# A change to a kernel

A Trainium2 kernel in raw Bass. Each change is traced through the code before it is run; then its result is given, and at the end why.

## The inputs

From the reference program:

~~~python
kernel_name = 'mk_perceiver_d1_seqx_r2_2c8477'
~~~

The reference program's inputs, by name, type and shape:

~~~text
x: float32 [1, 512, 512]
ctx_1024: float32 [1, 8192, 512]
L0_xattn_w_sim: float32 [1536]
L0_xattn_b_sim: float32 [1]
L0_xattn_W_qv: float32 [2048, 512]
L0_xattn_b_qv: float32 [512]
L0_attn_Wq: float32 [512, 1024]
L0_attn_bq: float32 [1024]
L0_attn_Wk: float32 [512, 256]
L0_attn_bk: float32 [256]
L0_attn_Wv: float32 [512, 256]
L0_attn_bv: float32 [256]
L0_attn_Wo: float32 [1024, 512]
L0_attn_bo: float32 [512]
L0_ffn_gate_w: float32 [512, 8]
L0_ffn_sh_gate: float32 [512, 1024]
L0_ffn_sh_up: float32 [512, 1024]
L0_ffn_sh_down: float32 [1024, 512]
L0_ffn_rt_gate: float32 [8, 512, 1024]
L0_ffn_rt_up: float32 [8, 512, 1024]
L0_ffn_rt_down: float32 [8, 1024, 512]
~~~

## The kernel

This version passes the check below. Parts that the changes do not touch are left out, as marked.

~~~python
from contextlib import ExitStack
import numpy as np
import concourse.bass as bass
from concourse import mybir
F32 = mybir.dt.float32
F32R = mybir.dt.float32r
I32 = mybir.dt.int32
ALU = mybir.AluOpType
ACT = mybir.ActivationFunctionType
AX = mybir.AxisListType.X
P = 128
N = 512
D = 512
NT = N // P
DC = D // P
CTX = 8192
CB = 512
JT = CB // P
BLOCKS = CTX // CB
UNITS = BLOCKS * NT
STEP = 2 * NT
HEADS, KV, HD = 16, 4, 64
QT = HEADS * HD // P
INNER = 1024
IC = INNER // P
E = 8
EPS = 1e-5
# ... lines 28 to 40 stand in the diff
    c = np.zeros((P, C_ALL), np.float32)
    i = np.arange(P)
    c[i, C_IDENT + i] = 1.0
    first = i % HD < HD // 2
    c[i[first] + HD // 2, C_ROT + i[first]] = -1.0
    c[i[~first] - HD // 2, C_ROT + i[~first]] = 1.0
    c[:, C_MASK:C_MASK + P] = np.where(i[None, :] > i[:, None], HIDDEN, 0.0)
    c[:, C_TRI:C_TRI + P] = i[:, None] < i[None, :]
    c[:, C_ONES:C_ONES + P] = 1.0
    c[:, C_IOTA:C_IOTA + P] = i[None, :]
    freq = np.float32(1.0) / np.float32(10000.0) ** (np.arange(0, HD, 2, dtype=np.float32) / np.float32(HD))
    angle = np.arange(N, dtype=np.float32)[None, :] * freq[i % (HD // 2)][:, None]
    c[:, C_COS:C_COS + N] = np.cos(angle)
    c[:, C_SIN:C_SIN + N] = np.sin(angle)
    c[:, C_PREF:C_PREF + E] = E - np.arange(E)[None, :]
    c[:, C_EPS] = EPS
    return c
class Memory:
    def __init__(self, nc, ctx):
        base = (nc.sbuf_base + 31) // 32 * 32
# ... lines 61 to 63 left out
        self.ps = ctx.enter_context(nc.psum_tensor("banks", [P, 8, 512], F32))
        self.x = at("x_res", 0, [P, NT, D])
        self.h = at("h_norm", 8, [P, NT, D])
        self.hT = at("hT", 16, [P, DC, N])
# ... lines 68 to 75 left out
        self.wT = small("wT", [P, ROWS])
# ... lines 77 to 81 left out
        self.negm = small("neg_max", [P, 2, NT])
        self.mx = small("block_max", [P, 2 * NT])
        self.alpha = small("alpha", [P, 2 * NT])
        self.rowsum = small("row_sum", [P, 2 * NT])
        self.den = small("denominator", [P, NT])
        self.rden = small("inv_denominator", [P, NT])
        self.bsim = small("b_sim", [P, 1])
# ... lines 89 to 95 left out
        self.gw = small("gate_w", [P, DC, E])
# ... lines 97 to 101 left out
        self.score = small("score", [P, NT])
# ... lines 103 to 107 left out
        self.bqv = at("b_qv_all", 198, [P, D])
        self.bo = at("b_o_all", 200, [P, D])
        self.bv = at("b_v_all", 202, [P, KV * HD])
        self.rows = at("rows", 203, [ROWS, P])
        self.w1all = at("w1_all", 203.5, [P, D])
# ... lines 113 to 116 left out
        self.gh = at("g_hi", 24, [P, DC, N], F32R)
        self.gl = at("g_lo", 32, [P, DC, N], F32R)
        self.raw = [at(f"ctx_raw{s}", 50 + 8 * s, [P, JT, D]) for s in range(2)]
# ... lines 120 to 131 left out
        self.w23, self.w23h, self.w23l = weight("w_qv23", 150, [P, 2, DC, D])
        self.w1, self.w1h, self.w1l = weight("w_qv1", 182, [P, DC, D], 82)
        self.w4 = at("w_qv4", 190, [P, DC, D])
# ... lines 135 to 184 left out
    def const(self, col, n=1, rows=P):
        return self.c[0:rows, col:col + n]
class Norm:
    def __init__(self, m, sem, tag, whole, parts, banks):
        self.m, self.whole, self.parts, self.banks = m, whole, parts, banks
# ... lines 190 to 195 left out
        self.hT = sem(f"{tag}_hT")
# ... lines 197 to 199 left out
    def vector_normalize(self, dve, t):
        m = self.m
        dve.bn_stats(m.stats[:, t, :], m.x[:, t, :]).then_inc(self.stats, 1)
        dve.wait_ge(self.stats, t + 1)
        dve.bn_aggr(m.mv[:, t, :], m.stats[:, t, :]).then_inc(self.var, 1)
        dve.wait_ge(self.sd, t + 1)
        dve.reciprocal(m.rstd[:, t:t + 1], m.sd[:, t:t + 1]).then_inc(self.rstd, 1)
        dve.wait_ge(self.rstd, t + 1)
        dve.tensor_scalar(m.h[:, t, :], m.x[:, t, :], m.mv[:, t, 0:1], m.rstd[:, t:t + 1],
                          ALU.subtract, ALU.mult).then_inc(self.h, 1)
    def vector_lo(self, dve, t):
        m, tok = self.m, slice(t * P, (t + 1) * P)
        dve.wait_ge(self.hT, t + 1)
        dve.tensor_tensor(m.hTl[:, :, tok], self.turned_tile(t), m.hTh[:, :, tok].bitcast(F32),
                          ALU.subtract).then_inc(self.hTl, 1)
    def scalar_root(self, act, t):
        m = self.m
        act.wait_ge(self.var, t + 1)
        act.activation(m.sd[:, t:t + 1], m.mv[:, t, 1:2], ACT.Sqrt, bias=m.const(C_EPS)).then_inc(self.sd, 1)
    def scalar_keep(self, act, t):
        m = self.m
        act.wait_ge(self.turned, t + 1)
        for dst in [m.hT] * self.whole + [m.hTh] * self.parts:
            last = act.activation(dst[:, :, t * P:(t + 1) * P], self.turned_tile(t), ACT.Copy)
        last.then_inc(self.hT, 1)
    def scalar(self, act):
        self.scalar_root(act, 0)
        for t in range(NT):
            if t + 1 < NT:
                self.scalar_root(act, t + 1)
            self.scalar_keep(act, t)
# ... lines 231 to 236 stand in the diff
        last.then_inc(self.turned, 1)
def product(pe, out, lhs, rhs, first, last):
    pe.matmul(out, lhs[0], rhs[0], start=first, stop=False)
    pe.matmul(out, lhs[0], rhs[1], start=False, stop=False)
    return pe.matmul(out, lhs[1], rhs[0], start=False, stop=last)
# ... lines 242 to 311 stand in the diff
    alpha_made, exp_made = sem("alpha_made"), sem("exp_made")
# ... lines 313 to 318 stand in the diff
    ident = m.const(C_IDENT, P)
    loops = UNITS // STEP
    def loaded(eng, base, n):
        slot, use = n // JT % 2, n // JT // 2 + 1
        eng.wait_ge(s.ctx_loaded[slot], base * 2 + 16 * use)
    def turns(eng, unit, prologue):
        prologue()
# ... lines 326 to 329 left out
                unit(base, k, False)
        for k in range(STEP):
            unit(UNITS - STEP, k, True)
    with nc.Block() as block:
        @block.sync
        def _(sp):
            def load(base, block_index, slot, k):
# ... lines 337 to 344 stand in the diff
        @block.gpsimd
        def _(pool):
            zeros = m.const(C_ZERO).to_broadcast([P, D])
            def split(base, n):
                slot = n // JT % 2
                loaded(pool, base, n)
                need(pool, attended, base, n // JT * JT - JT)
                raw, hi, lo = m.raw[slot][:, n % JT, :], m.nh[slot][:, n % JT, :], m.nl[slot][:, n % JT, :]
                pool.tensor_tensor(hi, raw, zeros, ALU.add).then_inc(n_hi, 1)
                need(pool, n_hi, base, n + 1)
                pool.tensor_tensor(lo, raw, hi.bitcast(F32), ALU.subtract).then_inc(n_lo, 1)
            def split_weights(part, c):
                raw, hi, lo = m.w23[:, part, c, :], m.w23h[:, part, c, :], m.w23l[:, part, c, :]
                n = part * DC + c
                pool.tensor_tensor(hi, raw, zeros, ALU.add).then_inc(w23_hi, 1)
                pool.wait_ge(w23_hi, n + 1)
                pool.tensor_tensor(lo, raw, hi.bitcast(F32), ALU.subtract)
            def unit(base, k, last):
                if not last or k + AHEAD_N < STEP:
                    split(base, k + AHEAD_N)
                if last:
                    if k == 0:
# ... lines 367 to 372 stand in the diff
        @block.tensor
        def _(pe):
            def turn_ctx(base, n):
                slot, bank = n // JT % 2, CT_BANK + n % 2
                loaded(pe, base, n)
                need(pe, ct_lo, base, n - 1)
                for c in range(DC):
                    last = pe.transpose(ps[:, bank, c * P:(c + 1) * P], m.raw[slot][:, n % JT, c * P:(c + 1) * P], ident)
                last.then_inc(ct_turned, 1)
# ... lines 382 to 387 stand in the diff
                    pe.matmul(ps[:, bank, :], m.gh[:, c, tok], m.th[slot][:, c, :], start=c == 0, stop=False)
                    pe.matmul(ps[:, bank, :], m.gh[:, c, tok], m.tl[slot][:, c, :], start=False, stop=False)
                    last = pe.matmul(ps[:, bank, :], m.gl[:, c, tok], m.th[slot][:, c, :], start=False, stop=c == DC - 1)
                last.then_inc(scored, 1)
            def turn_probs(base, u):
                need(pe, exp_made, base, u + 1)
                need(pe, pt_lo, base, u - 1)
                for j in range(JT):
                    last = pe.transpose(ps[:, PT_BANK + u % 2, j * P:(j + 1) * P], m.p[u % 2][:, j * P:(j + 1) * P], ident)
                last.then_inc(pt_turned, 1)
            def attend(base, u):
                slot, bank, b = u // NT % 2, O_BANK + u % 2, u % 2
                need(pe, pt_lo, base, u + 1)
                need(pe, n_lo, base, u // NT * JT + JT)
                need(pe, merged, base, u - 1)
                for j in range(JT):
                    col = slice(j * P, (j + 1) * P)
                    pe.matmul(ps[:, bank, :], m.pth[b][:, col], m.nh[slot][:, j, :], start=j == 0, stop=False)
                    pe.matmul(ps[:, bank, :], m.pth[b][:, col], m.nl[slot][:, j, :], start=False, stop=False)
                    last = pe.matmul(ps[:, bank, :], m.ptl[b][:, col], m.nh[slot][:, j, :], start=False, stop=j == JT - 1)
                last.then_inc(attended, 1)
            def unit(base, k, last):
                if not last or k < STEP - 1:
                    turn_probs(base, k)
                if last and k == STEP - 2:
                    turn_probs(base, k + 1)
                if not last or k + AHEAD_CT < STEP:
                    turn_ctx(base, k + AHEAD_CT)
                if not last or k + AHEAD_S < STEP:
# ... lines 417 to 427 stand in the diff
            def ctx_hi(base, n):
                need(act, ct_turned, base, n + 1)
                need(act, scored, base, n // JT * NT - NT)
                act.activation(m.th[n // JT % 2][:, :, n % JT * P:(n % JT + 1) * P],
                               ps[:, CT_BANK + n % 2, :].rearrange("p (c n) -> p c n", c=DC),
                               ACT.Copy).then_inc(ct_hi, 1)
            def exps(base, v):
                i, new, b = v % NT, v // NT % 2, v % STEP
                need(act, negm_made, base, v + 1)
                act.activation(m.alpha[:, b:b + 1], m.negm[:, 1 - new, i:i + 1], ACT.Exp, scale=-1.0,
                               bias=m.negm[:, new, i:i + 1]).then_inc(alpha_made, 1)
                need(act, pt_turned, base, v - 1)
                act.activation(m.p[v % 2][:, :], ps[:, S_BANK + v % 2, :], ACT.Exp, bias=m.negm[:, new, i:i + 1],
                               accum_out=m.rowsum[:, b:b + 1]).then_inc(exp_made, 1)
            def probs_hi(base, u):
                need(act, pt_turned, base, u + 1)
                need(act, attended, base, u - 1)
                act.activation(m.pth[u % 2][:, :], ps[:, PT_BANK + u % 2, :], ACT.Copy).then_inc(pt_hi, 1)
            def unit(base, k, last):
                probs_hi(base, k)
                if not last or k + AHEAD_CT < STEP:
                    ctx_hi(base, k + AHEAD_CT)
# ... lines 450 to 457 stand in the diff
        @block.vector
        def _(dve):
            def ctx_lo(base, n):
                slot, col = n // JT % 2, slice(n % JT * P, (n % JT + 1) * P)
                need(dve, ct_hi, base, n + 1)
                dve.tensor_tensor(m.tl[slot][:, :, col], ps[:, CT_BANK + n % 2, :].rearrange("p (c n) -> p c n", c=DC),
                                  m.th[slot][:, :, col].bitcast(F32), ALU.subtract).then_inc(ct_lo, 1)
            def maxes(base, v):
                i, new, b = v % NT, v // NT % 2, v % STEP
                need(dve, scored, base, v + 1)
                dve.tensor_reduce(m.mx[:, b:b + 1], ps[:, S_BANK + v % 2, :], AX, ALU.max).then_inc(maxed, 1)
                need(dve, maxed, base, v + 1)
                dve.scalar_tensor_tensor(m.negm[:, new, i:i + 1], m.mx[:, b:b + 1], -1.0, m.negm[:, 1 - new, i:i + 1],
                                         ALU.mult, ALU.min).then_inc(negm_made, 1)
            def probs_lo(base, u):
                need(dve, pt_hi, base, u + 1)
                dve.tensor_tensor(m.ptl[u % 2][:, :], ps[:, PT_BANK + u % 2, :], m.pth[u % 2][:, :].bitcast(F32),
                                  ALU.subtract).then_inc(pt_lo, 1)
            def merge(base, u):
                i, b = u % NT, u % STEP
# ... lines 478 to 485 stand in the diff
            def unit(base, k, last):
                probs_lo(base, k)
                if not isinstance(base, int) or base + k > 0:
                    merge(base, k - 1) if k else merge(base, -1)
                if not last or k + AHEAD_CT < STEP:
# ... lines 491 to 504 stand in the diff
                    dve.tensor_tensor_reduce(out=m.junk[:, :], in0=m.h[:, t, :], in1=m.w1all[:, :], scale=1.0, scalar=0.0,
                                             op0=ALU.mult, op1=ALU.add, accum_out=m.e1[:, t:t + 1]).then_inc(e1_made, 1)
            turns(dve, unit, prologue)
            token_sums()
            merge(UNITS - STEP, STEP - 1)
def cross_output(nc, m, d, sem, s):
    ln = Norm(m, sem, "ln1", False, True, [5, 6, 7, 0])
# ... lines 512 to 520 left out
    ps = m.ps
    out_bank = ln.banks
# ... lines 523 to 525 left out
    with nc.Block() as block:
        @block.sync
        def _(sp):
            sp.dma_start(m.wkv[:, 0, :, :], d["Wk"].rearrange("(c p) n -> p c n", p=P)).then_inc(wkv_loaded, 16)
            sp.dma_start(m.wkv[:, 1, :, :], d["Wv"].rearrange("(c p) n -> p c n", p=P)).then_inc(wkv_loaded, 16)
            sp.dma_start(m.wq[:, :, :], d["Wq"].rearrange("(c p) n -> p c n", p=P)).then_inc(wq_loaded, 16)
        @block.tensor
        def _(pe):
# ... lines 534 to 543 left out
            def feed(t, lhs, rhs, start, stop):
                tok = slice(t * P, (t + 1) * P)
# ... lines 546 to 569 left out
        def _(act):
            for c in range(DC):
                act.activation(m.hTh[:, c, :], m.hT[:, c, :], ACT.Copy).then_inc(enc_hi, 1)
            for t in range(NT):
                act.wait_ge(hq_turned, t + 1)
                act.activation(m.hqTh[:, :, t * P:(t + 1) * P], turned_tile(t), ACT.Copy).then_inc(hqT_hi, 1)
# ... lines 576 to 578 left out
            for t in range(NT):
                act.wait_ge(eh_whole, t + 1)
                act.activation(m.ehTh[:, :, t * P:(t + 1) * P], m.ehT[:, :, t * P:(t + 1) * P], ACT.Copy).then_inc(eh_hi, 1)
            act.wait_ge(wkv_loaded, 32)
            for k in range(2):
                act.activation(m.wkvh[:, k, :, :], m.wkv[:, k, :, :], ACT.Copy).then_inc(wkv_hi, 1)
            for c in range(DC):
                act.wait_ge(w14, c + 1)
                act.activation(m.w1h[:, c, :], m.w1[:, c, :], ACT.Copy).then_inc(w14_hi, 1)
            act.wait_ge(wq_loaded, 16)
            for c in range(DC):
                act.activation(m.wqh[:, c, :], m.wq[:, c, :], ACT.Copy).then_inc(wq_hi, 1)
            ln.scalar(act)
        @block.gpsimd
        def _(pool):
            for c in range(DC):
                pool.wait_ge(enc_hi, c + 1)
                pool.tensor_tensor(m.hTl[:, c, :], m.hT[:, c, :], m.hTh[:, c, :].bitcast(F32), ALU.subtract).then_inc(enc_lo, 1)
            pool.wait_ge(s.bias_loaded, 96)
            for t in range(NT):
                pool.tensor_tensor(m.x[:, t, :], m.x[:, t, :], m.bqv[:, :], ALU.add).then_inc(xb, 1)
            for k in range(2):
                pool.wait_ge(wkv_hi, k + 1)
                pool.tensor_tensor(m.wkvl[:, k, :, :], m.wkv[:, k, :, :], m.wkvh[:, k, :, :].bitcast(F32), ALU.subtract)
            for c in range(DC):
                pool.wait_ge(wq_hi, c + 1)
                pool.tensor_tensor(m.wql[:, c, :], m.wq[:, c, :], m.wqh[:, c, :].bitcast(F32), ALU.subtract)
        @block.vector
        def _(dve):
            dve.scalar_tensor_tensor(m.mcol[:, :], m.negm[:, 1, :], -1.0, m.e1[:, :], ALU.mult, ALU.add).then_inc(mcol0, 1)
            dve.reciprocal(m.rden[:, :], m.den[:, :]).then_inc(rden, 1)
            dve.wait_ge(mcol0, 1)
            dve.wait_ge(s.bias_loaded, 96)
            dve.tensor_scalar(m.mcol[:, :], m.mcol[:, :], m.bsim[:, 0:1], None, ALU.add).then_inc(mcol, 1)
            dve.wait_ge(rden, 1)
            for t in range(NT):
                dve.tensor_scalar(m.o[:, t, :], m.o[:, t, :], m.rden[:, t:t + 1], None, ALU.mult).then_inc(hq, 1)
# ... lines 616 to 618 left out
            dve.tensor_scalar(m.r1[:, 1:2], m.r1[:, 0:1], -1.0, None, ALU.mult).then_inc(rmax, 1)
            for t in range(NT):
                tok = slice(t * P, (t + 1) * P)
                dve.wait_ge(hqT_hi, t + 1)
                dve.tensor_tensor(m.hqTl[:, :, tok], turned_tile(t), m.hqTh[:, :, tok].bitcast(F32), ALU.subtract).then_inc(hqT_lo, 1)
            for t in range(NT):
                tok = slice(t * P, (t + 1) * P)
                dve.tensor_tensor(m.ehT[:, :, tok], m.hT[:, :, tok], turned_tile(t), ALU.mult).then_inc(eh_whole, 1)
            for t in range(NT):
                tok = slice(t * P, (t + 1) * P)
                dve.wait_ge(eh_hi, t + 1)
                dve.tensor_tensor(m.ehTl[:, :, tok], m.ehT[:, :, tok], m.ehTh[:, :, tok].bitcast(F32), ALU.subtract).then_inc(eh_lo, 1)
            dve.wait_ge(rexp, 1)
            dve.reciprocal(m.r1[:, 3:4], m.r1[:, 2:3]).then_inc(rinv, 1)
            for c in range(DC):
                if c:
                    dve.wait_ge(hc_sum, c)
                dve.tensor_tensor_reduce(out=m.junk[:, :], in0=m.hT[:, c, :], in1=m.mrow[:, :], scale=1.0, scalar=0.0,
                                         op0=ALU.mult, op1=ALU.add, accum_out=m.hc[:, c:c + 1]).then_inc(hc_sum, 1)
            dve.wait_ge(hc_sum, DC)
            dve.wait_ge(rinv, 1)
            dve.tensor_scalar(m.hc[:, :], m.hc[:, :], m.r1[:, 3:4], None, ALU.mult).then_inc(hc, 1)
            dve.wait_ge(hc, 1)
            dve.wait_ge(s.w14_loaded, 32)
            for c in range(DC):
                dve.scalar_tensor_tensor(m.w1[:, c, :], m.w4[:, c, :], m.hc[:, c:c + 1], m.w1[:, c, :],
                                         ALU.mult, ALU.add).then_inc(w14, 1)
            for c in range(DC):
                dve.wait_ge(w14_hi, c + 1)
                dve.tensor_tensor(m.w1l[:, c, :], m.w1[:, c, :], m.w1h[:, c, :].bitcast(F32), ALU.subtract).then_inc(w14_lo, 1)
            for t in range(NT):
                dve.wait_ge(fed, t + 1)
                dve.wait_ge(xb, t + 1)
                dve.tensor_tensor(m.x[:, t, :], m.x[:, t, :], ps[:, out_bank[t], :], ALU.add).then_inc(x1, 1)
# ... lines 653 to 657 left out
class Pieces:
    SLOTS = 6
# ... lines 660 to 685 left out
    def scalar_hi(self, act, n):
        raw, hi = self.raw_loaded(act, n)
        act.activation(hi[:, :, :], raw[:, :, :], ACT.Copy).then_inc(self.hi_made[n % self.SLOTS], 4)
    def vector_hi(self, dve, n):
        raw, hi = self.raw_loaded(dve, n)
        dve.tensor_copy(hi[:, :, :], raw[:, :, :]).then_inc(self.hi_made[n % self.SLOTS], 4)
    def pool_hi(self, pool, n, zeros):
        raw, hi = self.raw_loaded(pool, n)
        for c in range(4):
            pool.tensor_tensor(hi[:, c, :], raw[:, c, :], zeros, ALU.add).then_inc(self.hi_made[n % self.SLOTS], 1)
    def lo(self, eng, n):
        raw, hi, lo = self.m.piece[n % self.SLOTS]
        eng.wait_ge(self.hi_made[n % self.SLOTS], 4 * (n // self.SLOTS + 1))
        eng.tensor_tensor(lo[:, :, :], raw[:, :, :], hi[:, :, :].bitcast(F32),
                          ALU.subtract).then_inc(self.lo_made[n % self.SLOTS], 1)
    def wait(self, pe, n):
        raw, hi, lo = self.m.piece[n % self.SLOTS]
        pe.wait_ge(self.lo_made[n % self.SLOTS], n // self.SLOTS + 1)
        return hi, lo
def self_attention(nc, m, d, sem, s):
    ln = Norm(m, sem, "ln2", True, True, [4, 5, 6, 7])
# ... lines 707 to 719 left out
    ps = m.ps
# ... lines 721 to 724 left out
        return sum(n for _, _, n in units[:u + 1])
    def outputs_through(t):
        return sum(unit[0] <= t for unit in units)
    def head_place(u, k):
        t, _, n = units[u]
# ... lines 730 to 734 left out
    with nc.Block() as block:
        @block.sync
        def _(sp):
            sp.dma_start(m.wo[:, :, :], d["Wo"].rearrange("(c p) n -> p c n", p=P)).then_inc(wo_loaded, 16)
            sp.wait_ge(projected, len(tiles))
            sp.wait_ge(v_ps, NT)
            for n in (1, 2, 3):
                pieces.load(sp, n)
            sp.wait_ge(split_done, len(tiles))
            pieces.load(sp, 0)
            sp.wait_ge(scored, AU)
            for n in (4, 5):
                pieces.load(sp, n)
        @block.gpsimd
        def _(pool):
# ... lines 750 to 771 left out
        def _(pe):
# ... lines 773 to 780 left out
            def score(u):
                t, first, n = units[u]
                pe.wait_ge(split_done, 2 + (first + n) // 2)
                if u >= 2:
                    pe.wait_ge(exped, exps_through(u - 2))
                elif u:
                    pe.wait_ge(biased_hi, len(tiles))
                for k in range(n):
                    i, col = head_place(u, k)
                    g, bank = (first + k) // (HEADS // KV), u % 2 * 2 + i
                    q, w = m.q2[:, first + k, t * P:(t + 1) * P], (t + 1) * P
                    pe.matmul(ps[:, bank, col:col + w], q, m.k2h[:, g, 0:w], start=True, stop=False)
                    last = pe.matmul(ps[:, bank, col:col + w], q, m.k2l[:, g, 0:w], start=False, stop=True)
                last.then_inc(scored, 1)
            for j, (kind, c) in enumerate(tiles):
# ... lines 796 to 804 left out
                if 1 <= j <= NT:
# ... lines 806 to 808 left out
                    for dc in range(DC):
                        tok = slice(t * P, (t + 1) * P)
# ... lines 811 to 817 left out
            def turn(u):
                t, _, n = units[u]
# ... lines 820 to 880 left out
        def _(act):
# ... lines 882 to 907 left out
            def exps(u):
                t, _, n = units[u]
# ... lines 910 to 950 left out
        def _(dve):
# ... lines 952 to 978 left out
            def maxes(u):
                (t, _, n), bank, slot = units[u], u % 2 * 2, u % 4
                w = (t + 1) * P
                scores = ps[:, bank:bank + 2, 0:n // 2 * w].rearrange("p b (h w) -> p b h w", w=w)
                dve.wait_ge(scored, u + 1)
                mask = m.const(C_MASK, P).unsqueeze(1).unsqueeze(1).to_broadcast([P, 2, n // 2, P])
                dve.tensor_tensor(scores[:, :, :, t * P:w], scores[:, :, :, t * P:w], mask, ALU.add).then_inc(masked, 1)
                dve.wait_ge(masked, u + 1)
                if u >= 4:
                    dve.wait_ge(exped, exps_through(u - 4))
                    dve.wait_ge(bias_made, u - 3)
                dve.tensor_reduce(m.amx[:, slot, 0:n].rearrange("p (b h) -> p b h", b=2), scores, AX, ALU.max).then_inc(maxed, 1)
                dve.wait_ge(maxed, u + 1)
                dve.tensor_scalar(m.anb[:, slot, 0:n], m.amx[:, slot, 0:n], -ATT_SCALE, None, ALU.mult).then_inc(bias_made, 1)
# ... lines 993 to 1049 left out
def feed_forward(nc, m, d, sem, s):
    lgT_ps, lgT, lg_ps, lg, top, eq, cand, first, onehot, th, score, rank_ps, own, rank, cnt, over, over_i = (
        sem(x) for x in ("lgT_summed", "lgT_made", "lg_turned", "lg_made", "top_made", "eq_made", "cand_made",
                         "first_made", "onehot_made", "tanh_made", "score_made", "rank_summed", "own_rank_made",
                         "rank_made", "counts_made", "over_made", "over_int_made"))
# ... lines 1055 to 1067 left out
    ps = m.ps
    ident = m.const(C_IDENT, P)
    HALF = INNER // 2
    with nc.Block() as block:
        @block.sync
        def _(sp):
            for n in range(pieces.SLOTS, count):
                before = n - pieces.SLOTS
                e, name, half = pieces.order[before]
                if before % 2 == 0:
                    sp.wait_ge(first_used, before // 2 + 1)
                elif e == pieces.SHARED:
                    sp.wait_ge(sh_out if name == "down" else sh_in, 4 * (half + 1) if name == "up" else NT)
                elif name == "up":
                    sp.wait_ge(gu, 2 * e + half + 1)
                else:
                    sp.wait_ge(y_ps, e + 1)
                pieces.load(sp, n)
        @block.gpsimd
        def _(pool):
            zeros = m.const(C_ZERO).to_broadcast([P, DC, P])
            def split_tokens(e):
                own = m.xg[e // 4][:, :, e % 4 * P:(e % 4 + 1) * P]
                pool.wait_ge(xg, DC * (e // 4 + 1))
                if e >= 2:
                    pool.wait_ge(gu, 2 * (e - 1))
                pool.tensor_tensor(m.xgh[e % 2][:, :, :], own, zeros, ALU.add).then_inc(xg_hi, 1)
                pool.wait_ge(xg_hi, e + 1)
                pool.tensor_tensor(m.xgl[e % 2][:, :, :], own, m.xgh[e % 2][:, :, :].bitcast(F32),
                                   ALU.subtract).then_inc(xg_lo, 1)
            for n in range(pieces.SLOTS, count):
                if n == 2 * pieces.SLOTS - 1:
                    split_tokens(0)
                    split_tokens(1)
                if n % BY_POOL == BY_POOL - 1:
                    pieces.lo(pool, n)
                for e in range(2, E):
                    if n == pieces.number(e - 1, "gate", 0) + 4:
                        split_tokens(e)
        @block.tensor
        def _(pe):
# ... lines 1109 to 1165 left out
            for half in range(2):
                n = pieces.number(pieces.SHARED, "down", half)
                hi, lo = pieces.wait(pe, n)
                for t in range(NT):
                    tok = slice(t * P, (t + 1) * P)
# ... lines 1171 to 1253 left out
        def _(act):
# ... lines 1255 to 1319 left out
        def _(dve):
            def shared_act(k):
                dve.wait_ge(sh_sil, k + 1)
                own = m.sil[k % 2][:, :]
                dve.tensor_tensor(own, own, ps[:, 2 + k % 2, :], ALU.mult).then_inc(sh_act, 1)
# ... lines 1325 to 1327 left out
                dve.tensor_tensor(m.sactl[:, k, :], own, m.sacth[:, k, :].bitcast(F32), ALU.subtract).then_inc(sh_lo, 1)
            dve.wait_ge(lg_ps, 1)
            dve.tensor_copy(m.lg[:, :, :], ps[:, 5, 0:NT * E].rearrange("p (t e) -> p t e", t=NT)).then_inc(lg, 1)
# ... lines 1331 to 1336 left out
            dve.tensor_tensor(m.tmp8[:, :, :], m.eq[:, :, :], m.const(C_PREF, E).unsqueeze(1).to_broadcast(wide), ALU.mult).then_inc(cand, 1)
# ... lines 1338 to 1344 left out
            dve.tensor_scalar(m.score[:, :], m.score[:, :], 0.5, 0.5, ALU.mult, ALU.add).then_inc(score, 1)
            dve.wait_ge(score, 1)
            for t in range(NT):
                dve.tensor_scalar(m.h[:, t, :], m.h[:, t, :], m.score[:, t:t + 1], None, ALU.mult).then_inc(xs, 1)
# ... lines 1349 to 1352 left out
            dve.tensor_tensor(m.tmp8[:, :, :], ps[:, 6, 0:NT * E].rearrange("p (t e) -> p t e", t=NT), m.onehot[:, 0:NT, :], ALU.mult).then_inc(own, 1)
            dve.tensor_reduce(m.over[:, :], ps[:, 6, NT * E:(NT + 1) * E], AX, ALU.max).then_inc(cnt, 1)
            dve.wait_ge(own, 1)
            dve.tensor_reduce(m.rank[:, :], m.tmp8[:, :, :], AX, ALU.add).then_inc(rank, 1)
            dve.wait_ge(cnt, 1)
            dve.tensor_scalar(m.over[:, :], m.over[:, :], -float(P), 0.0, ALU.add, ALU.max).then_inc(over, 1)
# ... lines 1359 to 1366 left out
            def select(half):
# ... lines 1368 to 1370 left out
                for t in range(NT):
                    for q in range(4):
                        dve.tensor_scalar(m.sel[:, t, q, :], m.const(C_IOTA, P), m.rank[:, t:t + 1],
                                          m.onehot[:, t, 4 * half + q:4 * half + q + 1], ALU.is_equal, ALU.mult).then_inc(sel, 1)
# ... lines 1375 to 1386 left out
            for t in range(NT):
                dve.wait_ge(xs_hi, t + 1)
                dve.tensor_tensor(m.xsl[:, t, :], m.h[:, t, :], m.xsh[:, t, :].bitcast(F32), ALU.subtract).then_inc(xs_lo, 1)
            split(8, 10)
            for t in range(NT):
                dve.wait_ge(sh_out, t + 1)
                dve.tensor_tensor(m.x[:, t, :], m.x[:, t, :], ps[:, 4 + t, :], ALU.add).then_inc(x3, 1)
            split(10, 12)
            def act_of(n):
# ... lines 1396 to 1398 left out
                dve.tensor_tensor(a, a, ps[:, 2 * half + 1, :], ALU.mult).then_inc(act_made, 1)
            def lo_of_act(n):
# ... lines 1401 to 1403 left out
                dve.tensor_tensor(m.actTl[e % 2][:, own], ps[:, 4, :], m.actTh[e % 2][:, own].bitcast(F32),
                                  ALU.subtract).then_inc(actT_lo, 1)
            def lo_of_y(e):
                dve.wait_ge(y_hi, e + 1)
                dve.tensor_tensor(m.yl[:, e % 4, :], ps[:, 5, :], m.yh[:, e % 4, :].bitcast(F32), ALU.subtract).then_inc(y_lo, 1)
            def add_back(half):
                for t in range(NT):
# ... lines 1411 to 1414 left out
                    dve.tensor_tensor(m.x[:, t, :], m.x[:, t, :], ps[:, bank, :], ALU.add).then_inc(added, 1)
# ... lines 1416 to 1439 left out
def overflow(nc, m, d, sem):
# ... lines 1441 to 1443 left out
    ps = m.ps
# ... lines 1445 to 1451 left out
    with nc.Block() as block:
        @block.gpsimd
        def _(pool):
            pool.memset(m.over[:, :], 0.0).then_inc(added, 1)
        @block.sync
        def _(sp):
            def body(tile, e, n):
                sp.wait_ge(added, n * NT + 1)
                for w, name in ((m.wg, "rt_gate"), (m.wu, "rt_up"), (m.wd, "rt_down")):
                    sp.dma_start(w[:, :, :], d[name][e].rearrange("(c p) n -> p c n", p=P)).then_inc(loaded, 16)
            rounds(sp, body)
        @block.tensor
        def _(pe):
# ... lines 1465 to 1500 left out
        def _(act):
            act.activation(m.xsh[:, :, :], m.h[:, :, :], ACT.Copy).then_inc(xs_hi, 1)
            def body(tile, e, n):
                act.wait_ge(selT_ps, n + 1)
                act.activation(m.oselT[:, :], ps[:, 0, :], ACT.Copy).then_inc(selT, 1)
                act.wait_ge(xg_ps, n + 1)
                act.activation(m.oxg[:, :, :], ps[:, 1, :].rearrange("p (c n) -> p c n", c=DC), ACT.Copy).then_inc(xg, 1)
                for half in range(2):
                    act.wait_ge(gu, n * 2 + half + 1)
                    act.activation(m.oact[:, half * HALF:(half + 1) * HALF], ps[:, 2 + 2 * half, :], ACT.Silu).then_inc(sil, 1)
                act.wait_ge(a_ps, n + 1)
                act.activation(m.oactT[:, :], ps[:, 6:8, :], ACT.Copy).then_inc(actT, 1)
                act.wait_ge(y_ps, n + 1)
                act.activation(m.oyh[:, :], ps[:, 0, :], ACT.Copy).then_inc(y_hi, 1)
            rounds(act, body)
        @block.vector
        def _(dve):
            dve.tensor_scalar(m.rank[:, :], m.rank[:, :], -float(P), None, ALU.add).then_inc(moved, 1)
            dve.wait_ge(xs_hi, 1)
            dve.tensor_tensor(m.xsl[:, :, :], m.h[:, :, :], m.xsh[:, :, :].bitcast(F32), ALU.subtract).then_inc(xs_lo, 1)
            def body(tile, e, n):
                dve.wait_ge(added, n * NT + 1)
                dve.wait_ge(moved, tile + 1)
                for t in range(NT):
                    dve.tensor_scalar(m.osel[:, t, :], m.const(C_IOTA, P), m.rank[:, t:t + 1], m.onehot[:, t, bass.ds(e, 1)],
                                      ALU.is_equal, ALU.mult).then_inc(sel, 1)
                for half in range(2):
                    dve.wait_ge(sil, n * 2 + half + 1)
                    a = m.oact[:, half * HALF:(half + 1) * HALF]
                    dve.tensor_tensor(a, a, ps[:, 3 + 2 * half, :], ALU.mult).then_inc(act_made, 1)
                dve.wait_ge(y_hi, n + 1)
                dve.tensor_tensor(m.oyl[:, :], ps[:, 0, :], m.oyh[:, :].bitcast(F32), ALU.subtract).then_inc(y_lo, 1)
                dve.wait_ge(put, n + 1)
                for t in range(NT):
                    dve.tensor_tensor(m.x[:, t, :], m.x[:, t, :], ps[:, 2 + t, :], ALU.add).then_inc(added, 1)
            with dve.Fori(0, ROUNDS) as tile:
                with dve.Fori(0, E) as e:
                    body(tile, e, tile * E + e)
                dve.wait_ge(sel, (tile + 1) * E * NT)
                dve.tensor_scalar(m.rank[:, :], m.rank[:, :], -float(P), None, ALU.add).then_inc(moved, 1)
def store(nc, m, out, stored):
    with nc.Block() as block:
        @block.sync
        def _(sp):
            sp.dma_start(out.rearrange("o (t p) d -> p (o t) d", p=P), m.x[:, :, :]).then_inc(stored, 16)
            sp.wait_ge(stored, 16)
class Signals:
    pass
def perceiver_block(nc, d, out, phases=6):
    with ExitStack() as ctx:
        m = Memory(nc, ctx)
        s = Signals()
        made = []
        def sem(name):
# ... lines 1555 to 1563 stand in the diff
            made.clear()
        if phases > 2:
            self_attention(nc, m, d, sem, s)
        if phases > 3:
            feed_forward(nc, m, d, sem, s)
        if phases > 4:
            beyond = nc.values_load(m.over_i[0:1, 0:1], min_val=0, max_val=N,
# ... lines 1571 to 1576 left out
_NAMES = {"x": "x", "ctx_1024": "ctx", "L0_xattn_w_sim": "w_sim", "L0_xattn_b_sim": "b_sim", "L0_xattn_W_qv": "W_qv",
          "L0_xattn_b_qv": "b_qv", "L0_attn_Wq": "Wq", "L0_attn_bq": "bq", "L0_attn_Wk": "Wk", "L0_attn_bk": "bk",
          "L0_attn_Wv": "Wv", "L0_attn_bv": "bv", "L0_attn_Wo": "Wo", "L0_attn_bo": "bo", "L0_ffn_gate_w": "gate_w",
          "L0_ffn_sh_gate": "sh_gate", "L0_ffn_sh_up": "sh_up", "L0_ffn_sh_down": "sh_down",
          "L0_ffn_rt_gate": "rt_gate", "L0_ffn_rt_up": "rt_up", "L0_ffn_rt_down": "rt_down"}
def kernel(**inputs):
# ... lines 1583 to 1586 left out
    arrays["consts"] = constants()
# ... lines 1588 to 1593 left out
~~~

## The check

Each version is built for the chip and then run in the instruction-level simulator with its race detector on. The run must end, and the outputs must be finite and agree with the reference within bounds. A version can fail by a data race, a semaphore race, a deadlock, NaN or inf, wrong values, a read of memory that it has not written, or a refusal by the build. The simulator fills memory that was never written with NaN and refuses most reads of bytes that still belong to an earlier tile.

## Change 1, to the kernel above

~~~diff
--- before.py
+++ after.py
@@ -28,13 +28,13 @@
 FAR = 3e38
 HIDDEN = -1e30
 ATT_SCALE = HD ** -0.5
-C_IDENT, C_ROT, C_MASK, C_TRI, C_ONES, C_IOTA = (k * P for k in range(6))
-C_COS = 6 * P
+C_IDENT, C_EPS, C_ZERO = 0, P, P + 1
+C_HEAD = P + 2
+C_ROT, C_MASK, C_TRI, C_ONES, C_IOTA = (C_HEAD + k * P for k in range(5))
+C_COS = C_HEAD + 5 * P
 C_SIN = C_COS + N
 C_PREF = C_SIN + N
-C_EPS = C_PREF + E
-C_ZERO = C_EPS + 1
-C_ALL = C_ZERO + 1
+C_ALL = C_PREF + E
 R_W1, R_W2, R_W3, R_BQ, R_BK = 0, DC, 2 * DC, 3 * DC, 3 * DC + QT
 ROWS = R_BK + 2
 def constants():
@@ -231,6 +231,8 @@
     def tensor(self, pe, t):
         m = self.m
         pe.wait_ge(self.h, t + 1)
+        if self.banks[t] in self.banks[:t]:
+            pe.wait_ge(self.hT, t - 1)
         for c in range(DC):
             last = pe.transpose(m.ps[:, self.banks[t], c * P:(c + 1) * P], m.h[:, t, c * P:(c + 1) * P],
                                 m.const(C_IDENT, P))
@@ -242,70 +244,7 @@
 def need(eng, sem, base, n):
     if not isinstance(base, int) or base + n > 0:
         eng.wait_ge(sem, base + n)
-def setup(nc, m, d, sem, s):
-    ln = Norm(m, sem, "ln0", True, False, [0, 1, 2, 3])
-    s_consts, s_x, s_rows, s_bias = sem("consts_loaded"), sem("x_loaded"), sem("rows_loaded"), sem("bias_loaded")
-    rows_turned, wT_ready, g_whole, g_hi = sem("rows_turned"), sem("wT_ready"), sem("g_whole_made"), sem("g_hi_made")
-    g_lo = sem("g_lo_made")
-    s.ctx_loaded = [sem(f"ctx_loaded{k}") for k in range(2)]
-    s.w23_loaded, s.w14_loaded = sem("w23_loaded"), sem("w14_loaded")
-    s.bias_loaded = s_bias
-    s.ctx = d["ctx"].rearrange("o (b p t) d -> (o b) p t d", p=P, t=JT)
-    with nc.Block() as block:
-        @block.sync
-        def _(sp):
-            sp.dma_start(m.x[:, :, :], d["x"].rearrange("o (t p) d -> p (o t) d", p=P)).then_inc(s_x, 16)
-            sp.dma_start(m.c[:, :], d["consts"]).then_inc(s_consts, 16)
-            sp.dma_start(m.rows[0:3 * DC, :], d["w_sim"].rearrange("(a p) -> a p", p=P)).then_inc(s_rows, 16)
-            sp.dma_start(m.rows[R_BQ:R_BK, :], d["bq"].rearrange("(a p) -> a p", p=P)).then_inc(s_rows, 16)
-            sp.dma_start(m.rows[R_BK:ROWS, :], d["bk"].rearrange("(a p) -> a p", p=P)).then_inc(s_rows, 16)
-            for k in range(2):
-                sp.dma_start(m.raw[k][:, :, :], s.ctx[k]).then_inc(s.ctx_loaded[k], 16)
-            sp.dma_start(m.w1all[:, :], d["w_sim"][0:D].partition_broadcast(P)).then_inc(s_bias, 16)
-            sp.dma_start(m.bqv[:, :], d["b_qv"].partition_broadcast(P)).then_inc(s_bias, 16)
-            sp.dma_start(m.bo[:, :], d["bo"].partition_broadcast(P)).then_inc(s_bias, 16)
-            sp.dma_start(m.bv[:, :], d["bv"].partition_broadcast(P)).then_inc(s_bias, 16)
-            sp.dma_start(m.bsim[:, :], d["b_sim"].partition_broadcast(P)).then_inc(s_bias, 16)
-            sp.dma_start(m.gw[:, :, :], d["gate_w"].rearrange("(c p) e -> p c e", p=P)).then_inc(s_bias, 16)
-            wqv = d["W_qv"].rearrange("(a c p) n -> a p c n", p=P, a=4)
-            for k in range(2):
-                sp.dma_start(m.w23[:, k, :, :], wqv[1 + k]).then_inc(s.w23_loaded, 16)
-            sp.dma_start(m.w1[:, :, :], wqv[0]).then_inc(s.w14_loaded, 16)
-            sp.dma_start(m.w4[:, :, :], wqv[3]).then_inc(s.w14_loaded, 16)
-        @block.tensor
-        def _(pe):
-            pe.wait_ge(s_consts, 16)
-            pe.wait_ge(s_rows, 48)
-            pe.transpose(m.ps[:, 7, 0:ROWS], m.rows[:, :], m.const(C_IDENT, ROWS, ROWS)).then_inc(rows_turned, 1)
-            for t in range(NT):
-                ln.tensor(pe, t)
-        @block.scalar
-        def _(act):
-            act.wait_ge(rows_turned, 1)
-            act.activation(m.wT[:, :], m.ps[:, 7, 0:ROWS], ACT.Copy).then_inc(wT_ready, 1)
-            act.wait_ge(s_consts, 16)
-            ln.scalar(act)
-        @block.vector
-        def _(dve):
-            dve.memset(m.den[:, :], 0.0)
-            dve.memset(m.negm[:, 1, :], FAR)
-            dve.wait_ge(s_x, 16)
-            for t in range(NT):
-                ln.vector_normalize(dve, t)
-            dve.wait_ge(wT_ready, 1)
-            dve.wait_ge(ln.hT, NT)
-            for c in range(DC):
-                dve.tensor_scalar(m.g[:, c, :], m.hT[:, c, :], m.wT[:, R_W3 + c:R_W3 + c + 1],
-                                  m.wT[:, R_W2 + c:R_W2 + c + 1], ALU.mult, ALU.add).then_inc(g_whole, 1)
-            for c in range(DC):
-                dve.wait_ge(g_whole, c + 1)
-                dve.tensor_copy(m.gh[:, c, :], m.g[:, c, :]).then_inc(g_hi, 1)
-            for c in range(DC):
-                dve.wait_ge(g_hi, c + 1)
-                dve.tensor_tensor(m.gl[:, c, :], m.g[:, c, :], m.gh[:, c, :].bitcast(F32), ALU.subtract).then_inc(g_lo, 1)
-            dve.wait_ge(g_lo, DC)
-            dve.memset(m.o[:, :, :], 0.0)
-def cross_attention(nc, m, sem, s):
+def cross_attention(nc, m, d, sem, s):
     ct_turned, ct_hi, ct_lo = sem("ctxT_turned"), sem("ctxT_hi_made"), sem("ctxT_lo_made")
     n_hi, n_lo = sem("ctx_hi_made"), sem("ctx_lo_made")
     scored, maxed, negm_made = sem("scored"), sem("block_maxed"), sem("negm_made")
@@ -313,6 +252,14 @@
     pt_turned, pt_hi, pt_lo = sem("probsT_turned"), sem("probsT_hi_made"), sem("probsT_lo_made")
     attended, den_made, merged = sem("attended_made"), sem("den_made"), sem("merged")
     w23_hi, e1_made = sem("w23_hi_made"), sem("e1_made")
+    ln = Norm(m, sem, "ln0", True, False, [6, 7, 6, 7])
+    head_loaded, consts_loaded, x_loaded = sem("head_loaded"), sem("consts_loaded"), sem("x_loaded")
+    rows_loaded, rows_turned, wT_ready = sem("rows_loaded"), sem("rows_turned"), sem("wT_ready")
+    g_whole, g_hi, g_lo = sem("g_whole_made"), sem("g_hi_made"), sem("g_lo_made")
+    cleared = sem("sums_cleared")
+    s.ctx_loaded = [sem(f"ctx_loaded{k}") for k in range(2)]
+    s.w23_loaded, s.w14_loaded, s.bias_loaded = sem("w23_loaded"), sem("w14_loaded"), sem("bias_loaded")
+    s.ctx = d["ctx"].rearrange("o (b p t) d -> (o b) p t d", p=P, t=JT)
     S_BANK, PT_BANK, CT_BANK, O_BANK = 0, 2, 4, 6
     AHEAD_S, AHEAD_CT, AHEAD_N = 2, 6, 4
     ps = m.ps
@@ -337,8 +284,29 @@
                 need(sp, ct_turned, base, JT * (k + 1))
                 need(sp, n_lo, base, JT * (k + 1))
                 sp.dma_start(m.raw[slot][:, :, :], s.ctx[block_index]).then_inc(s.ctx_loaded[slot], 16)
+            x_tiles = d["x"].rearrange("o (t p) d -> p (o t) d", p=P)
+            sp.dma_start(m.x[:, 0:2, :], x_tiles[:, 0:2, :]).then_inc(x_loaded, 16)
+            sp.dma_start(m.c[:, 0:C_HEAD], d["consts"][:, 0:C_HEAD]).then_inc(head_loaded, 16)
+            sp.dma_start(m.rows[0:3 * DC, :], d["w_sim"].rearrange("(a p) -> a p", p=P)).then_inc(rows_loaded, 16)
+            sp.dma_start(m.rows[R_BQ:R_BK, :], d["bq"].rearrange("(a p) -> a p", p=P)).then_inc(rows_loaded, 16)
+            sp.dma_start(m.rows[R_BK:ROWS, :], d["bk"].rearrange("(a p) -> a p", p=P)).then_inc(rows_loaded, 16)
+            sp.dma_start(m.raw[0][:, :, :], s.ctx[0]).then_inc(s.ctx_loaded[0], 16)
+            sp.dma_start(m.x[:, 2:4, :], x_tiles[:, 2:4, :]).then_inc(x_loaded, 16)
+            sp.dma_start(m.raw[1][:, :, :], s.ctx[1]).then_inc(s.ctx_loaded[1], 16)
             for k in range(2):
                 load(0, 2 + k, k, k)
+            sp.dma_start(m.c[:, C_HEAD:], d["consts"][:, C_HEAD:]).then_inc(consts_loaded, 16)
+            sp.dma_start(m.w1all[:, :], d["w_sim"][0:D].partition_broadcast(P)).then_inc(s.bias_loaded, 16)
+            sp.dma_start(m.bqv[:, :], d["b_qv"].partition_broadcast(P)).then_inc(s.bias_loaded, 16)
+            sp.dma_start(m.bo[:, :], d["bo"].partition_broadcast(P)).then_inc(s.bias_loaded, 16)
+            sp.dma_start(m.bv[:, :], d["bv"].partition_broadcast(P)).then_inc(s.bias_loaded, 16)
+            sp.dma_start(m.bsim[:, :], d["b_sim"].partition_broadcast(P)).then_inc(s.bias_loaded, 16)
+            sp.dma_start(m.gw[:, :, :], d["gate_w"].rearrange("(c p) e -> p c e", p=P)).then_inc(s.bias_loaded, 16)
+            wqv = d["W_qv"].rearrange("(a c p) n -> a p c n", p=P, a=4)
+            for k in range(2):
+                sp.dma_start(m.w23[:, k, :, :], wqv[1 + k]).then_inc(s.w23_loaded, 16)
+            sp.dma_start(m.w1[:, :, :], wqv[0]).then_inc(s.w14_loaded, 16)
+            sp.dma_start(m.w4[:, :, :], wqv[3]).then_inc(s.w14_loaded, 16)
             with sp.Fori(1, loops - 1) as turn:
                 for k in range(2):
                     load(turn * STEP, turn * 2 + 2 + k, k, k)
@@ -367,6 +335,7 @@
                         pool.wait_ge(s.w23_loaded, 32)
                     split_weights(k // DC, k % DC)
             def prologue():
+                pool.wait_ge(head_loaded, 16)
                 for n in range(AHEAD_N):
                     split(0, n)
             turns(pool, unit, prologue)
@@ -382,6 +351,8 @@
             def score(base, v):
                 slot, i, bank = v // NT % 2, v % NT, S_BANK + v % 2
                 need(pe, ct_lo, base, v // NT * JT + JT)
+                if isinstance(base, int) and base == 0 and v < NT:
+                    pe.wait_ge(g_lo, v + 1)
                 need(pe, exp_made, base, v - 1)
                 tok = slice(i * P, (i + 1) * P)
                 for c in range(DC):
@@ -417,11 +388,20 @@
                     score(base, k + AHEAD_S)
                 attend(base, k)
             def prologue():
-                for n in range(AHEAD_CT):
+                pe.wait_ge(head_loaded, 16)
+                ln.tensor(pe, 0)
+                pe.wait_ge(rows_loaded, 48)
+                pe.transpose(ps[:, PT_BANK, 0:ROWS], m.rows[:, :], m.const(C_IDENT, ROWS, ROWS)).then_inc(rows_turned, 1)
+                ln.tensor(pe, 1)
+                for n in range(JT):
                     turn_ctx(0, n)
-                    if n == JT:
-                        score(0, 0)
+                score(0, 0)
                 score(0, 1)
+                ln.tensor(pe, 2)
+                ln.tensor(pe, 3)
+                for n in range(JT, AHEAD_CT):
+                    turn_ctx(0, n)
+                pe.wait_ge(ln.hT, NT)
             turns(pe, unit, prologue)
         @block.scalar
         def _(act):
@@ -450,8 +430,22 @@
                 if not last or k + AHEAD_S < STEP:
                     exps(base, k + AHEAD_S)
             def prologue():
-                for n in range(AHEAD_CT):
+                act.wait_ge(head_loaded, 16)
+                ln.scalar_root(act, 0)
+                ln.scalar_root(act, 1)
+                ln.scalar_keep(act, 0)
+                act.wait_ge(rows_turned, 1)
+                act.activation(m.wT[:, :], ps[:, PT_BANK, 0:ROWS], ACT.Copy).then_inc(wT_ready, 1)
+                ln.scalar_keep(act, 1)
+                for n in range(JT):
                     ctx_hi(0, n)
+                ln.scalar_root(act, 2)
+                ln.scalar_root(act, 3)
+                ln.scalar_keep(act, 2)
+                ln.scalar_keep(act, 3)
+                for n in range(JT, AHEAD_CT):
+                    ctx_hi(0, n)
+                act.wait_ge(cleared, 2)
                 exps(0, 0)
                 exps(0, 1)
             turns(act, unit, prologue)
@@ -478,8 +472,11 @@
                 need(dve, attended, base, u + 1)
                 need(dve, exp_made, base, u + 1)
                 need(dve, merged, base, u - NT + 1)
-                dve.scalar_tensor_tensor(m.o[:, i, :], m.o[:, i, :], m.alpha[:, b:b + 1], ps[:, O_BANK + u % 2, :],
-                                         ALU.mult, ALU.add).then_inc(merged, 1)
+                if isinstance(base, int) and base == 0 and u < NT:
+                    dve.tensor_copy(m.o[:, i, :], ps[:, O_BANK + u % 2, :]).then_inc(merged, 1)
+                else:
+                    dve.scalar_tensor_tensor(m.o[:, i, :], m.o[:, i, :], m.alpha[:, b:b + 1], ps[:, O_BANK + u % 2, :],
+                                             ALU.mult, ALU.add).then_inc(merged, 1)
                 need(dve, den_made, base, u - NT + 1)
                 dve.scalar_tensor_tensor(m.den[:, i:i + 1], m.den[:, i:i + 1], m.alpha[:, b:b + 1],
                                          m.rowsum[:, b:b + 1], ALU.mult, ALU.add).then_inc(den_made, 1)
@@ -491,14 +488,41 @@
                     ctx_lo(base, k + AHEAD_CT)
                 if not last or k + AHEAD_S < STEP:
                     maxes(base, k + AHEAD_S)
+            def make_g(t):
+                tok = slice(t * P, (t + 1) * P)
+                dve.wait_ge(ln.hT, t + 1)
+                for c in range(DC):
+                    dve.tensor_scalar(m.g[:, c, tok], m.hT[:, c, tok], m.wT[:, R_W3 + c:R_W3 + c + 1],
+                                      m.wT[:, R_W2 + c:R_W2 + c + 1], ALU.mult, ALU.add).then_inc(g_whole, 1)
+                dve.wait_ge(g_whole, DC * (t + 1))
+                dve.tensor_copy(m.gh[:, :, tok], m.g[:, :, tok]).then_inc(g_hi, 1)
+                dve.wait_ge(g_hi, t + 1)
+                dve.tensor_tensor(m.gl[:, :, tok], m.g[:, :, tok], m.gh[:, :, tok].bitcast(F32), ALU.subtract).then_inc(g_lo, 1)
             def prologue():
-                for n in range(AHEAD_CT):
+                dve.memset(m.den[:, :], 0.0).then_inc(cleared, 1)
+                dve.memset(m.negm[:, 1, :], FAR).then_inc(cleared, 1)
+                dve.wait_ge(x_loaded, 16)
+                ln.vector_normalize(dve, 0)
+                ln.vector_normalize(dve, 1)
+                dve.wait_ge(wT_ready, 1)
+                make_g(0)
+                for n in range(JT):
                     ctx_lo(0, n)
-                    if n == JT:
-                        maxes(0, 0)
+                make_g(1)
+                dve.wait_ge(x_loaded, 32)
+                ln.vector_normalize(dve, 2)
+                ln.vector_normalize(dve, 3)
+                dve.wait_ge(cleared, 2)
+                maxes(0, 0)
+                for n in range(JT, AHEAD_CT):
+                    ctx_lo(0, n)
+                make_g(2)
                 maxes(0, 1)
+                make_g(3)
+                dve.wait_ge(g_lo, NT)
             def token_sums():
                 dve.wait_ge(s.bias_loaded, 96)
+                dve.wait_ge(consts_loaded, 16)
                 for t in range(NT):
                     if t:
                         dve.wait_ge(e1_made, t)
@@ -1555,9 +1579,8 @@
             made.append(nc.alloc_semaphore(name))
             return made[-1]
         stored = nc.alloc_semaphore("stored")
-        setup(nc, m, d, sem, s)
         if phases > 1:
-            cross_attention(nc, m, sem, s)
+            cross_attention(nc, m, d, sem, s)
             cross_output(nc, m, d, sem, s)
             nc.clear_and_free_semaphores(made[:])
             nc.all_engine_barrier()
~~~

### Trace

1. The diff, hunk by hunk.
- Constants: the columns are reordered. C_IDENT=0, C_EPS=128 and C_ZERO=129 form a head of C_HEAD=130 columns; ROT to PREF follow.
- `Norm.tensor`: adds `wait_ge(self.hT, t - 1)` when a bank repeats.
- `setup` is deleted with its block. `cross_attention` takes `d`, a Norm "ln0" on banks [6,7,6,7], and new semaphores, among them `head_loaded`, `consts_loaded`, `x_loaded` and `cleared`.
- SP: x in two halves, consts in two parts, rows, raw and weights.
- Pool: a `head_loaded` wait. PE `score`: a `g_lo` wait for base 0, v<4. PE, ACT and DVE prologues interleave the norm with the context work.
- `merge`: the first four units copy into `m.o`. `make_g(t)` works per token tile. `token_sums` waits `consts_loaded`. The driver call changes.

2. Constants. C_ALL = C_PREF + E = 130+640+1024+8 = 1802, and the old total was 768+1024+8+2 = 1802. The size is unchanged. Identity, eps and zero lie in columns 0 to 129, which the head DMA writes. C_ONES, C_IOTA and the rest lie in the tail, waited for by DVE in `token_sums` through `consts_loaded` 16. The users in `cross_attention` are PE (ident, `head_loaded` 16), ACT (eps, `head_loaded` 16) and Pool (zeros, `head_loaded` 16). Each waits at the top of its prologue. These close.

3. Norm banks. Tile 2 uses bank 6 again, so PE waits `hT` >= 1; tile 3 uses bank 7 and waits `hT` >= 2. `hT` is raised by `scalar_keep` in tile order on ACT, so tile 0's read of bank 6 is finished. `parts` is False, so `vector_lo` is not a reader. Before `attend(0,0)` writes bank 6, PE has `wait_ge(ln.hT, NT)`. Bank 2 holds the turned rows; ACT reads it before raising `exp_made`, and `turn_probs(0,0)` needs `exp_made` 1. The banks close.

4. Could the prologues deadlock?
- PE: ln 0, rows, ln 1, turn 0..3, score 0, score 1, ln 2, ln 3, turn 4, 5, then `hT` 4.
- ACT: root 0, 1, keep 0, wT, keep 1, ctx_hi 0..3, root 2, 3, keep 2, 3, ctx_hi 4, 5, exps.
- DVE: normalize 0, 1, wT, make_g(0), ctx_lo 0..3, make_g(1), normalize 2, 3, maxes 0, ctx_lo 4, 5, make_g(2), maxes 1, make_g(3).
PE turn 2 needs `ct_lo` 1, which DVE gives after make_g(0); that needs `hT` 1 and wT, both earlier on ACT. Score 0 needs `ct_lo` 4 and `g_lo` 1; score 1 needs `g_lo` 2, from make_g(1), which needs `hT` 2. Normalize 2 needs `sd` 3, which ACT gives after ctx_hi 3, already fed. ln 2 needs `h` 3, and ctx_lo 4 needs turn 4 after ln 3, given `h` 4. Exps 0 needs `negm_made` 1. `score(0,2)` in unit 0 needs `g_lo` 3, given by make_g(2). No cycle appears.

5. New data paths. `g_whole` rises by 4 per tile and is waited at 4(t+1); `g_hi` and `g_lo` rise by one per tile. PE reads all DC chunks of `gh`/`gl` for tile v after `g_lo` v+1, and the in-order `hi` copy precedes `lo`. `m.o` for u in 0..3 at base 0 is first written by the copy, so the dropped memset is not missed; u=4 reads it after `merged` 1. `den` and `negm` are cleared by DVE; ACT waits `cleared` 2 before reading `negm`, and DVE waits it too. Whether `g` shares bytes with `p`, `th` or `nh` is decided by left-out address lines.

6. The x loads. SP issues, with no wait between them:
`sp.dma_start(m.x[:, 0:2, :], x_tiles[:, 0:2, :]).then_inc(x_loaded, 16)`
then the head, three row loads and `raw[0]`, then
`sp.dma_start(m.x[:, 2:4, :], x_tiles[:, 2:4, :]).then_inc(x_loaded, 16)`.
DVE does `dve.wait_ge(x_loaded, 16)` and then `bn_stats` on `m.x[:, 0, :]`. Can 16 be reached without the whole first half? The Trainium skill's DMA page states that the increment of 16 is made of +1 writes from up to 16 engines that finish independently, and that when two DMAs in flight share one semaphore, a wait for the first can pass on early completions of the second. Being first on SP's queue does not help: the page says completion is not FIFO per issuing engine. An SP wait between the two issues would close it. The first wait SP meets is in `load(0, 2, 0, 0)`, on `ct_turned` and `n_lo`, after the second x DMA and after `raw[1]`. So nothing orders the second increment after DVE's wait for 16: different increments can meet that wait.

7. Do the other shared semaphores have the same shape? `rows_loaded` carries three DMAs and is waited only at 48, the full total. `bias_loaded` is waited at 96 for six, `w23_loaded` at 32 for two. `head_loaded` and `consts_loaded` carry one each. `ctx_loaded[0]` gets its second load only after `ct_turned` 4 and `n_lo` 4; PE and Pool reach these after their own waits at 16, so that partial wait is ordered. `cleared` has two increments from one engine, waited at 2. `x_loaded` at 16 of 32 is the only intermediate wait over unordered increments. In the deleted `setup`, x was one DMA on `s_x`, waited at its full 16.

8. Weighing. Banks, g pieces, constants and the engine order close on printed lines. The `x_loaded` >= 16 wait stands with two unordered DMAs behind it, in the program itself on every schedule; a read of half-landed x could follow from it, but the ambiguous wait comes first and would be what the race detector names. The forecast is a semaphore race at DVE's first x wait.

Verdict before the run: it fails with a semaphore race (chance of passing: 6 in 100).

### Result

The version failed with a semaphore race.

~~~text
SemaphoreRace: DVE (I-1780) waits for semaphore $128 x_loaded >= 16, which can be met by SP (I-212) (incremented it to 16) and also by SP (I-218) (incremented it to 32): on hardware the wait may pass after either.
~~~

## Trying a fix

Step 6 of the trace found this fault: DVE (I-1780) waits for `x_loaded` >= 16, while SP's I-212 and I-218 both add 16 with nothing ordering them. Each half of x needs its own semaphore; an SP wait would also serve, but would hold back later loads.

~~~diff
--- before.py
+++ after.py
@@ -254,5 +254,6 @@
     w23_hi, e1_made = sem("w23_hi_made"), sem("e1_made")
     ln = Norm(m, sem, "ln0", True, False, [6, 7, 6, 7])
-    head_loaded, consts_loaded, x_loaded = sem("head_loaded"), sem("consts_loaded"), sem("x_loaded")
+    head_loaded, consts_loaded = sem("head_loaded"), sem("consts_loaded")
+    x_loaded = [sem(f"x_loaded{k}") for k in range(2)]
     rows_loaded, rows_turned, wT_ready = sem("rows_loaded"), sem("rows_turned"), sem("wT_ready")
     g_whole, g_hi, g_lo = sem("g_whole_made"), sem("g_hi_made"), sem("g_lo_made")
@@ -286,5 +287,5 @@
                 sp.dma_start(m.raw[slot][:, :, :], s.ctx[block_index]).then_inc(s.ctx_loaded[slot], 16)
             x_tiles = d["x"].rearrange("o (t p) d -> p (o t) d", p=P)
-            sp.dma_start(m.x[:, 0:2, :], x_tiles[:, 0:2, :]).then_inc(x_loaded, 16)
+            sp.dma_start(m.x[:, 0:2, :], x_tiles[:, 0:2, :]).then_inc(x_loaded[0], 16)
             sp.dma_start(m.c[:, 0:C_HEAD], d["consts"][:, 0:C_HEAD]).then_inc(head_loaded, 16)
             sp.dma_start(m.rows[0:3 * DC, :], d["w_sim"].rearrange("(a p) -> a p", p=P)).then_inc(rows_loaded, 16)
@@ -292,5 +293,5 @@
             sp.dma_start(m.rows[R_BK:ROWS, :], d["bk"].rearrange("(a p) -> a p", p=P)).then_inc(rows_loaded, 16)
             sp.dma_start(m.raw[0][:, :, :], s.ctx[0]).then_inc(s.ctx_loaded[0], 16)
-            sp.dma_start(m.x[:, 2:4, :], x_tiles[:, 2:4, :]).then_inc(x_loaded, 16)
+            sp.dma_start(m.x[:, 2:4, :], x_tiles[:, 2:4, :]).then_inc(x_loaded[1], 16)
             sp.dma_start(m.raw[1][:, :, :], s.ctx[1]).then_inc(s.ctx_loaded[1], 16)
             for k in range(2):
@@ -502,5 +503,5 @@
                 dve.memset(m.den[:, :], 0.0).then_inc(cleared, 1)
                 dve.memset(m.negm[:, 1, :], FAR).then_inc(cleared, 1)
-                dve.wait_ge(x_loaded, 16)
+                dve.wait_ge(x_loaded[0], 16)
                 ln.vector_normalize(dve, 0)
                 ln.vector_normalize(dve, 1)
@@ -510,5 +511,5 @@
                     ctx_lo(0, n)
                 make_g(1)
-                dve.wait_ge(x_loaded, 32)
+                dve.wait_ge(x_loaded[1], 16)
                 ln.vector_normalize(dve, 2)
                 ln.vector_normalize(dve, 3)
~~~

Each x semaphore now receives one increment of 16 and is waited for at exactly 16, so no other DMA can meet either wait. The engine order is unchanged. One more semaphore is allocated, likely within the limit. The larger risk is a fault hidden so far: left-out addresses may let `m.g` or `m.hT` share bytes with `m.p` or `m.th`, which the interleaved prologues could now race on. Chance of passing: 82 in 100.

The patched version passed the check.

The pass confirms that separate semaphores remove the ambiguous wait, and that no fault in bank use, engine order or the left-out addresses feared in the forecast showed in the simulator; the patched version was not run on a chip. The patch cures the fault and adds no order between the loads. It keeps the whole change and costs one more semaphore. No other printed wait needs mending.

## Why change 1 failed

The deciding rule is in the Trainium skill's DMA page: engines finish a DMA independently and each adds its own +1, so with two DMAs in flight on one semaphore a wait for the first can pass early. Before the change x was one DMA on `s_x`, waited for at its full 16.

A chip would be exposed too: that page reports stale reads on trn2 from this pattern, so `bn_stats` could read unlanded rows of x (not run for this kernel).

The trace in hindsight. Step 6 decided it: it set both increments of `x_loaded` beside the wait at 16 and found SP's first wait only after both DMAs. Step 7's totals recount correctly: 48 for three row loads, 96 for six bias loads, 32 for two weight loads. Its claim that `x_loaded` is the only wait of this kind agrees with the patched version, which changes nothing else and passed. That pass also bears out, for the simulator, steps 3 and 4 on banks and deadlock, and it answers the doubt in step 5 about the bytes of `g`, whose address lines are left out: no fault came of them.

To carry over. When one load is split into several DMAs so that work can start on the first part, check every wait below the semaphore's total: unless something orders the later DMA's issue after that wait, or after the increments that it counts, the parts that the wait counts need a semaphore that the later parts do not raise, since order on SP's queue does not settle which DMA supplied the count.
